# A change to a kernel

A Trainium2 kernel in Tile. Each change is traced through the code before it is run; then its result is given, and at the end why.

## The inputs

From the reference program:

~~~python
kernel_name = 'mk_conv_seq_d2_conv_nchw256_82dc86'
~~~

The reference program's inputs, by name, type and shape:

~~~text
x: float32 [2, 256, 64, 64]
L0_conv_conv_w: float32 [64, 256, 3, 3]
L0_conv_conv_b: float32 [64]
L0_conv_bn_gamma: float32 [64]
L0_conv_bn_beta: float32 [64]
L0_conv_bn_mean: float32 [64]
L0_conv_bn_var: float32 [64]
L0_conv_prelu_w: float32 [1]
L1_conv_g_w: float32 [128, 256]
L1_conv_g_b: float32 [128]
L1_conv_theta_w: float32 [128, 256]
L1_conv_theta_b: float32 [128]
L1_conv_phi_w: float32 [128, 256]
L1_conv_phi_b: float32 [128]
L1_conv_wf_w: float32 [1, 256]
L1_conv_wf_b: float32 [1]
L1_conv_wz_w: float32 [256, 128]
L1_conv_wz_b: float32 [256]
L1_conv_bn_gamma: float32 [256]
L1_conv_bn_beta: float32 [256]
L1_conv_bn_mean: float32 [256]
L1_conv_bn_var: float32 [256]
~~~

## The kernel

This version passes the check below. Parts that the changes do not touch are left out, as marked.

~~~python
from contextlib import ExitStack
import concourse.bass as bass
from concourse import mybir
from concourse.bass import ds, ts
from concourse.masks import make_identity
from concourse._compat import with_exitstack
F32 = mybir.dt.float32
BF16 = mybir.dt.bfloat16
I32 = mybir.dt.int32
U32 = mybir.dt.uint32
I16 = mybir.dt.int16
AF = mybir.ActivationFunctionType
ALU = mybir.AluOpType
AX = mybir.AxisListType
PSUM = bass.MemoryType.PSUM
DRAM = bass.MemoryType.DRAM
P = 128
HW = 64
N = HW * HW
CB = 512
NCB = N // CB
NT = N // P
CT = 2
CR = 64
CI = 128
G = 2
EPS = 1e-5
HALVINGS = 26
KB = 4
UN = 2 * CB
NU = N // UN
TINY = 2.0**-60
STEEP = 2.0**40
SLACK = 2.0**-8
SLACK_REL = 2.0**-14
CG = CI + 3
CS = 2 * CI + 1
TH = 16
NR = 16
AHEAD = 0.7
HH = HW // 2
PARTS = [(0, 17), (17, 33), (33, 49), (49, 64)]
def both_layers(tc, a, out):
    nc = tc.nc
    with ExitStack() as keep:
        flag = keep.enter_context(tc.tile_pool(name="flag", bufs=1))
        rows_i = flag.tile([1, 1], I32, name="rows_i")
        sparse_path(tc, a, out, rows_i)
        n = nc.values_load(
            rows_i[0:1, 0:1],
            min_val=0,
            max_val=1 << 16,
            skip_runtime_bounds_check_because="a count of rows",
        )
        with tc.If(n > 0):
            dense_path(
                tc, a["x"], a["conv_w"], a["vec0"], a["g_wt"], a["g_b"], a["theta_w"], a["phi_w"],
                a["vec_ci"], a["wz_wt"], a["vec1"], out,
            )
class Beside:
    def __init__(self):
        self.pieces, self.flows, self.now = [], [], 0.0
        self.busy = {"D": 0.0, "A": 0.0}
# ... lines 64 to 92 stand in the diff
        self.now += dt
        while self.pieces and self.pieces[0][0] <= self.now:
            self.pieces.pop(0)[1]()
        while self.go():
            pass
    def rest(self):
        while self.pieces:
            self.pieces.pop(0)[1]()
    def end(self):
        self.rest()
        while self.flows:
            if not self.go():
                self.now += 0.5
@with_exitstack
def sparse_path(ctx: ExitStack, tc, a, out, rows_i):
    nc = tc.nc
    x = a["x"]
    B = x.shape[0]
    const = ctx.enter_context(tc.tile_pool(name="const", bufs=1))
    xpool = ctx.enter_context(tc.tile_pool(name="xpool", bufs=1))
    one = ctx.enter_context(tc.tile_pool(name="one", bufs=1))
    room = ctx.enter_context(tc.tile_pool(name="room", bufs=1))
    work = ctx.enter_context(tc.tile_pool(name="work", bufs=2))
    small = ctx.enter_context(tc.tile_pool(name="small", bufs=1))
    dram = ctx.enter_context(tc.tile_pool(name="dram", bufs=1, space=DRAM))
    ps_sim = ctx.enter_context(tc.tile_pool(name="ps_sim", bufs=3, space=PSUM))
    ps_av = ctx.enter_context(tc.tile_pool(name="ps_av", bufs=2, space=PSUM))
    ctx.enter_context(tc.manual_schedule())
    wu = one.tile([P, CT * 15, CR], F32, name="wu", tag="wu")
    w_sb = wu[:, 0 : CT * 9].rearrange("p (k t) o -> p k t o", k=CT)
    for kc in range(CT):
        nc.scalar.dma_start(out=w_sb[:, kc], in_=a["conv_w"][ts(kc, P)])
    v0 = const.tile([P, 6], F32, name="v0")
    nc.scalar.dma_start(out=v0, in_=a["vec0"])
    xbs = one.tile([P, B, KB, CT * P], F32, name="xbs", tag="xb")
    xs = []
    for b in range(B):
        x_sb = xpool.tile([P, CT, N], F32, name=f"x_{b}")
        xv = x[b].rearrange("(k p) n -> p k n", p=P)
        for r0, r1 in PARTS:
            for kc in range(CT):
                cols = ds(r0 * HW, (r1 - r0) * HW)
                nc.sync.dma_start(out=x_sb[:, kc, cols], in_=xv[:, kc, cols])
        xs.append(x_sb)
    v1 = const.tile([P, 5, CT], F32, name="v1")
    nc.sync.dma_start(out=v1, in_=a["vec1"])
    vci = const.tile([P, 5], F32, name="vci")
    nc.sync.dma_start(out=vci, in_=a["vec_ci"])
    gw_sb = const.tile([P, CT, CG], F32, name="gw_sb")
    nc.sync.dma_start(out=gw_sb[:, :, 0:CI], in_=a["g_wt"].rearrange("(k p) o -> p k o", p=P))
    gb_sb = const.tile([P, CG], F32, name="gb_sb")
    nc.sync.dma_start(out=gb_sb[:, 0:CI], in_=a["g_b"].to_broadcast((P, CI)))
    wz_sb = const.tile([P, CT * P], F32, name="wz_sb")
    nc.sync.dma_start(out=wz_sb, in_=a["wz_wt"])
    tp = room.tile([P, 3, CT * P], F32, name="tp", tag="S6")
# ... lines 148 to 152 left out
    wb = tp[:, 2].rearrange("p (d o) -> p d o", d=2)
    wc = small.tile([P, CT, CI], F32, name="wc", tag="wc")
    def weights():
# ... lines 156 to 162 left out
        for d in range(2):
            nc.vector.tensor_copy(wb[:, d], vci[:, 2 + d : 3 + d].to_broadcast([P, CI]))
        for kc in range(CT):
            nc.vector.tensor_copy(wc[:, kc], b1[:, kc : kc + 1].to_broadcast([P, CI]))
# ... lines 167 to 185 left out
    us = wu[:, CT * 9 :].rearrange("p (d k y) o -> p d k y o", d=2, k=CT)
# ... lines 187 to 196 left out
    def combine(b, vs, part, engine, edge, between=lambda: None):
        r0, r1 = PARTS[part]
        xe = xs[b].rearrange("p k (h w d) -> p k h w d", w=HH, d=2)[:, :, r0:r1]
        x0, x1 = xe[:, :, :, :, 0], xe[:, :, :, :, 1]
        v = [t[:, :, r0:r1] for t in vs]
        for kc in range(CT):
            engine.tensor_tensor(
# ... lines 204 to 206 left out
        for kc in range(CT):
            engine.tensor_tensor(
# ... lines 209 to 212 left out
        for kc in range(CT):
            engine.tensor_tensor(out=v[1][:, kc], in0=x0[:, kc], in1=x1[:, kc], op=ALU.add)
        for kc in range(CT):
            engine.tensor_tensor(out=v[2][:, kc], in0=x1[:, kc], in1=x0[:, kc], op=ALU.subtract)
    def pairs(b):
        return [room.tile([P, CT, HW, HH], F32, name=f"v{j}_{b}", tag=f"S{j}") for j in range(4)]
    def conv(b, vs, beside, ahead):
        e = room.tile([P, NCB, CB], F32, name=f"e_{b}", tag=f"S{4 + b}")
        R = CB // HW
        for jp in range(NCB // 2):
            ahead(jp)
            ps = ps_sim.tile([P, 4, R * HH], F32, name=f"cv_{b}_{jp}", tag="sim")
            for j in (0, 3, 1, 2):
                for i, (dy, kc) in enumerate((dy, kc) for dy in (1, 0, 2) for kc in range(CT)):
                    for h in range(2):
                        r = R * (2 * jp + h)
                        r0, r1 = max(r, 1 - dy), min(r + R, HW + 1 - dy)
                        nc.tensor.matmul(
                            ps[ts(h, CR), j, (r0 - r) * HH : (r1 - r) * HH],
                            lhsT=taps(j, kc, dy),
                            rhs=vs[j][:, kc, r0 + dy - 1 : r1 + dy - 1],
# ... lines 234 to 240 left out
            y = work.tile([P, R * HH, 2], F32, name=f"y_{b}_{jp}", tag="wb")
            nc.vector.scalar_tensor_tensor(y[:, :, 0], ps[:, 0], s0, c[:, 0], ALU.mult, ALU.add)
            nc.vector.scalar_tensor_tensor(y[:, :, 1], ps[:, 3], ns0, c[:, 0], ALU.mult, ALU.add)
# ... lines 244 to 247 left out
            nc.vector.tensor_scalar(t, y, 0.0, prelu, ALU.min, ALU.mult)
# ... lines 249 to 252 left out
    def thresholds(b, e, beside):
        et = dram.tile([N, CR], F32, name=f"et_{b}")
# ... lines 255 to 267 left out
            sq = work.tile([P, 2, 4, CR], F32, name=f"sq_{b}_{jp}", tag="wb")
# ... lines 269 to 272 left out
        nc.vector.tensor_scalar(thr, d, 1.0 - SLACK_REL, -1.0 - SLACK, ALU.mult, ALU.add)
        nthr = small.tile([P, NT], F32, name=f"nthr_{b}", tag="nthr", bufs=2)
        nc.vector.tensor_scalar_mul(nthr, thr, -1.0)
        lim = small.tile([P, NT], F32, name=f"lim_{b}", tag="lim", bufs=2)
        nc.vector.tensor_scalar(lim, d, 1.5 * SLACK_REL, 1.0 + 1.5 * SLACK, ALU.mult, ALU.add)
        return et, thr, nthr, lim
# ... lines 279 to 283 left out
    def survey(b, e, thr, nthr, lim, beside):
        over = small.tile([P, NT // 2, NU], F32, name=f"over_{b}", tag="over")
        m8 = one.tile([P, NT // 2, NU * 8], F32, name=f"top_{b}", tag="top")
        for i in range(0, NT, 2):
            for q in range(NU):
# ... lines 289 to 303 left out
        nc.vector.tensor_tensor(tot, tot, lim.rearrange(two, d=2)[:, :, 0], ALU.is_le)
        nc.vector.tensor_scalar(flag[:, :, 0], tot, -1.0, 1.0, ALU.mult, ALU.add)
        nc.vector.tensor_tensor(
            m8, m8, thr.rearrange(two, d=2)[:, :, 1:2].to_broadcast([P, NT // 2, NU * 8]), ALU.is_gt
# ... lines 308 to 312 left out
    def listed(b, et, flag, got, beside, where):
        d = {}
        def counts():
            pp = ps_av.tile([P, 3, P], F32, name=f"pp_{b}", tag="av")
# ... lines 317 to 320 left out
            nc.vector.tensor_tensor_scan(run, onesq[:, 0:NT], pp[:, 1, 0:NT], 0.0, ALU.mult, ALU.add)
            nc.vector.tensor_scalar(left[:, b, 0:1], run[:, NT - 1 : NT], float(KB * P), None, ALU.is_gt)
# ... lines 323 to 326 left out
            nc.vector.tensor_scalar(keep, pp[0:NT, 2], -1.0, 2.0, ALU.mult, ALU.add)
# ... lines 328 to 332 left out
            nc.vector.scalar_tensor_tensor(lo, hi, -float(P), pos, ALU.mult, ALU.add)
            off = small.tile([P, NT], F32, name=f"off_{b}", tag="off")
            nc.vector.tensor_scalar(off, flag, -float(2 * N), float(2 * N), ALU.mult, ALU.add)
            nc.vector.tensor_add(lo, lo, off)
            om = room.tile([P, 2, N], BF16, name=f"om_{b}", tag="S6")
            ohl = om[:, 0].rearrange("p (t q) -> p t q", q=P)
            nc.vector.tensor_tensor(
                ohl,
                iota[:, None, :].to_broadcast([P, NT, P]),
                lo[:, :, None].to_broadcast([P, NT, P]),
# ... lines 343 to 345 left out
            nc.vector.tensor_tensor(
                ohh,
                iota[:, None, 0:KB].to_broadcast([P, NT, KB]),
                hi[:, :, None].to_broadcast([P, NT, KB]),
# ... lines 350 to 352 left out
            nc.vector.tensor_mul(val[:, :, 0], ohh, iota[:, 0:NT, None].to_broadcast([P, NT, KB]))
            nc.vector.tensor_scalar(val[:, :, 1], ohh, lane, None, ALU.mult)
            nc.vector.tensor_copy(val[:, :, 2], ohh)
            d.update(ohl=ohl, val=val, keep=keep, mask=om[:, 1])
        def keeping():
            kd = dram.tile([1, N], BF16, name=f"kd_{b}")
            nc.sync.dma_start(out=kd.rearrange("o (t p) -> (o t) p", p=P), in_=d["keep"])
            mask = d["mask"]
            nc.sync.dma_start(out=mask, in_=kd.to_broadcast((P, N)))
            got["mask"] = mask
        def numbers():
            ohl, val = d["ohl"], d["val"]
            pj = ps_av.tile([P, 3, KB], F32, name=f"pj_{b}", tag="av")
# ... lines 366 to 370 left out
            nc.vector.scalar_tensor_tensor(row, lst[:, 0], float(P), lst[:, 1], ALU.mult, ALU.add)
            idx = small.tile([P, KB], U32, name=f"idx_{b}", tag="idx")
            nc.vector.tensor_copy(idx, row)
            xb = xbs[:, b]
            eb = work.tile([P, KB, 2, CR], F32, name=f"eb_{b}", tag="wb")
# ... lines 376 to 378 left out
            for k in range(KB):
                at = bass.IndirectOffsetOnAxis(ap=idx[:, k : k + 1], axis=0)
                nc.gpsimd.indirect_dma_start(
                    out=xb[:, k],
# ... lines 383 to 385 left out
                    element_offset=b * N * CT * P,
                )
            d.update(lst=lst, xb=xb, eb=eb)
            keeping()
        def columns():
            xb, eb = d["xb"], d["eb"]
            nc.scalar.copy(eb[:, :, 1], eb[:, :, 0])
            pe = ps_av.tile([P, KB, P], F32, name=f"pe_{b}", tag="av")
            for k in range(KB):
                nc.tensor.transpose(pe[:, k], eb[:, k].rearrange("p d c -> p (d c)"), ident)
            ec = one.tile([P, KB, P], F32, name=f"ec_{b}", tag="ec")
            nc.scalar.copy(ec, pe)
            for k in range(KB):
                nc.scalar.mul(xb[:, k], xb[:, k], d["lst"][:, 2, k : k + 1])
            got.update(xb=xb, ec=ec)
# ... lines 401 to 403 left out
    def doubled(b, got, beside, at, gap):
        def part(ct, q):
            held = small.tile([P, 1], F32, name=f"held_{b}_{ct}_{q}", tag="held")
            nc.gpsimd.tensor_copy(held, beside.mark)
            xq = xs[b][:, ct, ts(q, UN)]
            nc.gpsimd.tensor_tensor(out=xq, in0=xq, in1=got["mask"][:, ts(q, UN)], op=ALU.mult)
        for q in range(NU):
            for ct in range(CT):
                beside.add(at + (CT * q + ct) * gap, lambda ct=ct, q=q: part(ct, q))
    def rows(b, e, got, beside, pace):
        mq = one.tile([P, KB, NU * 8], F32, name=f"mq_{b}", tag="mq")
        m8 = small.tile([P, KB, 8], F32, name=f"m8_{b}", tag="m8")
        zs = [room.tile([P, N], F32, name=f"z_{b}_{k}", tag=f"S{k}") for k in range(KB)]
        got.update(zs=zs)
        nbs = {}
        def one_unit(k, q):
            ps = unit(b, e, f"rw{k}", lambda h: got["ec"][ts(h, CR), k], q)
            nc.scalar.copy(zs[k][:, ts(q, UN)], ps)
            nc.vector.max(mq[:, k, ts(q, 8)], zs[k][:, ts(q, UN)])
        def threshold(k):
# ... lines 424 to 426 left out
            cs = small.tile([P, 8], F32, name=f"cs_{b}_{k}", tag="cs", bufs=2)
            nc.vector.tensor_tensor_scan(cs, onesq[:, 0:8], z8, -1.0, ALU.mult, ALU.add)
            nc.vector.tensor_mul(cs, cs, invk)
            tau = small.tile([P, 1], F32, name=f"tau_{b}_{k}", tag="tau", bufs=2)
            nc.vector.tensor_reduce(tau, cs, AX.X, ALU.max)
            nc.vector.tensor_tensor(left[:, b, 1 + k : 2 + k], z8[:, 7:8], tau, ALU.is_gt)
            nb = small.tile([P, 1], F32, name=f"nb_{b}_{k}", tag="nb", bufs=4)
            nc.vector.scalar_tensor_tensor(nb, tau, -1.0, m8[:, k, 0:1], ALU.mult, ALU.subtract)
            nbs[k] = nb
        def relu(k, q):
            z = zs[k][:, ts(q, UN)]
            if q % 2 == 0:
                nc.scalar.activation(z, z, AF.Relu, bias=nbs[k])
            else:
                nc.vector.tensor_scalar(z, z, nbs[k], 0.0, ALU.add, ALU.max)
        for k in range(KB):
            for q in range(NU):
                beside.add((k * NU + q) * pace, lambda k=k, q=q: one_unit(k, q))
            beside.add((k + 1) * NU * pace, lambda k=k: threshold(k))
            for q in range(NU):
                beside.add(((k + 1) * NU + q) * pace + 0.3, lambda k=k, q=q: relu(k, q))
    def attend(b, got, beside):
        xb, zs = got["xb"], got["zs"]
        for j in range(NCB):
            ps = ps_sim.tile([P, CT, CB], F32, name=f"av_{b}_{j}", tag="sim")
            for ct in range(CT):
                for k in range(KB):
                    nc.tensor.matmul(
                        ps[:, ct],
                        lhsT=xb[:, k, ts(ct, P)],
                        rhs=zs[k][:, ts(j, CB)],
                        start=(k == 0),
                        stop=(k == KB - 1),
                    )
                    beside.step(0.9)
            for ct in range(CT):
                dst = xs[b][:, ct, ts(j, CB)]
                nc.vector.scalar_tensor_tensor(dst, ps[:, ct], b1[:, ct : ct + 1], dst, ALU.add, ALU.add)
            beside.use("D", 1.4)
            beside.mark = dst[:, 0:1]
    def project(b, ga, m0, m1):
        ps = ps_av.tile([P, 3, CG], F32, name=f"g_{b}_{m0}", tag="av")
        for m in range(m0, m1):
            for kc in range(CT):
                nc.tensor.matmul(
                    ps[:, m - m0],
                    lhsT=xs[b][:, kc, ts(m, P)],
                    rhs=gw_sb[:, kc, :],
                    start=(kc == 0),
                    stop=(kc == CT - 1),
                )
# ... lines 478 to 501 stand in the diff
            nc.sync.dma_start(out=ov[:, ct, cols], in_=xc)
    class Ranked:
        def __init__(self, b, ga, R, at):
# ... lines 505 to 511 stand in the diff
            bs = ga[:, 0:R, CI]
            nc.vector.tensor_mul(t[:, 0], bs, bs)
            nc.vector.tensor_scalar(t[:, 0], t[:, 0], TINY * TINY, 2.0 * TINY, ALU.is_lt, ALU.mult)
            nc.vector.tensor_add(t[:, 0], t[:, 0], bs)
            for d, bits in ((1, 3), (2, 1), (3, 2)):
                nc.vector.tensor_scalar(
                    t[:, d].bitcast(I32), t[:, 0].bitcast(I32), -4, bits, ALU.bitwise_and, ALU.bitwise_or
                )
            nc.vector.tensor_copy(self.key, t[:, 3])
            self.bound = small.tile([P, 2, R], F32, name=f"bound_{b}", tag=f"bound{b}")
            nc.vector.tensor_tensor(self.bound[:, 0], t[:, 1], t[:, 2], ALU.min)
            nc.vector.tensor_tensor(self.bound[:, 1], t[:, 1], t[:, 2], ALU.max)
            nc.vector.tensor_scalar_mul(self.bound, self.bound, -STEEP)
            self.kb = self.at("kb", [P, R * P], F32)
            spread(f"k{b}", self.key, self.kb, 0, R)
            self.junk = self.at("junk", [P, 2, R * P], BF16)
            self.cnt = small.tile([P, R, 3], F32, name=f"cnt_{b}", tag=f"cnt{b}")
            nc.vector.memset(self.cnt[:, 0, 0:1], 0.0)
            self.rank = small.tile([P, R], U32, name=f"rank_{b}", tag=f"rank{b}")
            self.sg = dram.tile([R * P, CI + 2], F32, name=f"sg_{b}")
            self.tb = dram.tile([R * P + 1, CS], F32, name=f"tb_{b}")
            zero = work.tile([1, CS], F32, name=f"zero_{b}", tag="wb")
            nc.gpsimd.memset(zero, 0.0)
            nc.sync.dma_start(out=self.tb[0:1], in_=zero)
            self.a = small.tile([P, 2, NT], F32, name=f"a_{b}", tag=f"a{b}")
        def turn(self):
            nc.vector.tensor_copy(self.a[:, 0], self.ga[:, :, CI + 2])
            nc.vector.tensor_scalar_mul(self.a[:, 1], self.a[:, 0], -1.0)
        def above(self, t, on_act):
            kb, cnt = self.kb, self.cnt
            n = self.R * P
            for d, (c0, c1) in enumerate(((0, t * P), (t * P, n))):
                if c0 == c1:
                    continue
                if on_act:
                    nc.scalar.activation(
                        self.junk[:, 0, c0:c1], kb[:, c0:c1], AF.Sign, scale=STEEP,
                        bias=self.bound[:, d, t : t + 1], accum_out=cnt[:, t, d : d + 1],
                    )
                else:
                    nc.vector.tensor_scalar(
                        self.junk[:, 1, c0:c1], kb[:, c0:c1], self.key[:, t : t + 1], None,
                        (ALU.is_ge, ALU.is_gt)[d], ALU.add, accum_out=cnt[:, t, d : d + 1],
                    )
        def place(self, t, on_act):
            b, cnt = self.b, self.cnt
            nc.vector.scalar_tensor_tensor(
                self.junk[:, 1, ts(t, P)], self.kb[:, ts(t, P)], self.key[:, t : t + 1], low,
                ALU.is_equal, ALU.mult, accum_out=cnt[:, t, 2:3],
            )
            rk = small.tile([P, 1], F32, name=f"rk_{b}_{t}", tag="rk", bufs=2)
            nc.vector.tensor_add(rk, cnt[:, t, 0:1], cnt[:, t, 1:2])
            if on_act:
                nc.vector.tensor_scalar(rk, rk, 0.5, 0.5 * self.R * P, ALU.mult, ALU.add)
            nc.vector.tensor_tensor(self.rank[:, t : t + 1], rk, cnt[:, t, 2:3], ALU.add)
            nc.gpsimd.indirect_dma_start(
                out=self.sg,
                out_offset=bass.IndirectOffsetOnAxis(ap=self.rank[:, t : t + 1], axis=0),
                in_=self.ga[:, t, 0 : CI + 2],
                in_offset=None,
            )
        def load(self):
            b, R = self.b, self.R
            sv = self.sg.rearrange("(p t) c -> p t c", p=P)
# ... lines 576 to 582 stand in the diff
            b, R, tab = self.b, self.R, self.tab[h]
            if h == 0:
                self.kr = small.tile([P, R + 2], F32, name=f"kr_{b}", tag=f"kr{b}")
                nc.vector.memset(self.kr[:, R : R + 1], 1.0)
                nc.vector.tensor_scalar_mul(self.kr[:, R + 1 : R + 2], lane, float(R))
            nc.vector.tensor_copy(self.kr[:, ts(h, TH)], tab[:, :, CI + 1])
            nc.vector.tensor_mul(
                tab[:, :, CI + 1 : CS], tab[:, :, 0:CI], tab[:, :, CI : CI + 1].to_broadcast([P, TH, CI])
            )
        def sums(self, t0, t1):
            at = lambda t: self.tab[t // TH][:, t % TH]
            for t in range(max(1, t0), t1):
                nc.vector.tensor_add(at(t), at(t), at(t - 1))
        def before(self):
            self.po = ps_av.tile([P, CB], F32, name=f"po_{self.b}", tag="av")
            nc.tensor.matmul(self.po[:, 0:CS], lhsT=tri, rhs=self.tab[-1][:, TH - 1], start=True, stop=True)
        def raised(self, h):
            tv = self.tb[1 : self.R * P + 1].rearrange("(p t) c -> p t c", p=P)
            nc.vector.tensor_add(
                self.tab[h], self.tab[h], self.po[:, None, 0:CS].to_broadcast([P, TH, CS])
            )
            nc.sync.dma_start(out=tv[:, ts(h, TH)], in_=self.tab[h])
        def limits(self):
            self.lim = small.tile([P, 2], F32, name=f"lims_{self.b}", tag=f"lims{self.b}")
            nc.vector.tensor_scalar_mul(self.lim[:, 0:1], self.kr[:, 0:1], -1.0)
# ... lines 608 to 618 stand in the diff
            for t in range(4):
                nc.tensor.matmul(self.pk[:, t], lhsT=self.oh[:, ts(t, P)], rhs=self.kr, start=True, stop=True)
        def counts(self, i):
            b, R, pk = self.b, self.R, self.pk
            above = small.tile([P, 4, R], F32, name=f"above_{b}_{i}", tag="ohh")
            na = self.a[:, 1, ts(i, 4), None].to_broadcast([P, 4, R])
            nc.vector.tensor_tensor(above, pk[:, :, 0:R], na, ALU.is_gt)
            kf = small.tile([P, 4], F32, name=f"kf_{b}_{i}", tag="kf", bufs=2)
            nc.vector.tensor_reduce(kf, above, AX.X, ALU.add)
            nc.vector.tensor_mul(kf, kf, pk[:, :, R])
            nc.vector.tensor_tensor(self.k[:, ts(i, 4)], kf, pk[:, :, R + 1], ALU.add)
        def fetch(self, t):
            if t == 0:
                self.r = self.at("r", [P, TH, CS], F32)
            nc.gpsimd.indirect_dma_start(
                out=self.r[:, t % TH],
                out_offset=None,
                in_=self.tb,
                in_offset=bass.IndirectOffsetOnAxis(ap=self.k[:, t : t + 1], axis=0),
            )
        def taken(self, i, rest=None):
            b, r, mine = self.b, self.r, range(4 * i, 4 * i + 4)
            yield 0.0, "D", 1.1
            for t in mine:
                rt = r[:, t % TH]
# ... lines 644 to 650 stand in the diff
            for t in mine:
                if t + TH < NT:
                    self.fetch(t + TH)
            ps = ps.rearrange("p t c -> p (t c)")
            def scaled(yT):
                if rest is None:
                    nc.scalar.activation(yT, ps, AF.Identity, scale=1.0 / N)
                else:
# ... lines 659 to 665 stand in the diff
                    break
# ... lines 667 to 679 stand in the diff
            self.load()
            yield 8.0, "D", 2.4
            self.products(0)
            for h in range(1, R // TH):
                yield 0.0, "D", 2.4
# ... lines 685 to 704 stand in the diff
            for t in range(TH):
# ... lines 706 to 720 stand in the diff
        for q in range(NU):
            py = ps_sim.tile([P, UN], F32, name=f"py_{q}", tag="sim")
            for m in range(NR, NT):
                nc.scalar.activation(
                    f[:, m % 4, :], ab[:, ts(q, UN)], AF.Relu, bias=ga[:, m, CI : CI + 1]
                )
                for h in range(2):
                    nc.tensor.matmul(
                        py[:, ts(h, CB)],
                        lhsT=ga[:, m, 0:CI],
                        rhs=f[:, m % 4, ts(h, CB)],
                        start=(m == NR),
                        stop=(m == NT - 1),
                    )
                beside.step(1.75, A=1.16)
            beside.use("A", 1.1)
            nc.scalar.activation(rest()[:, ts(q, UN)], py, AF.Identity, scale=1.0 / N)
    def on_dve(out, x, f):
        nc.vector.tensor_scalar_mul(out, x, f)
    def on_pool(out, x, f):
        nc.gpsimd.tensor_scalar_mul(out, x, f)
    got = [{}, {}]
    beside = Beside()
    v = pairs(0)
    combine(0, v, 0, nc.vector, on_dve, tap_sums)
    s0 = const.tile([P, 1], F32, name="s0")
    b0 = const.tile([P, 1], F32, name="b0")
    nc.vector.tensor_scalar_add(s0, v0[:, 4:5], EPS)
    nc.scalar.activation(s0, s0, AF.Sqrt)
    nc.vector.reciprocal(s0, s0)
    nc.vector.tensor_mul(s0, s0, v0[:, 1:2])
    nc.vector.tensor_sub(b0, v0[:, 0:1], v0[:, 3:4])
    nc.vector.tensor_mul(b0, b0, s0)
    nc.vector.tensor_add(b0, b0, v0[:, 2:3])
    ns0 = const.tile([P, 1], F32, name="ns0")
    nc.vector.tensor_scalar_mul(ns0, s0, -1.0)
    prelu = v0[:, 5:6]
    combine(0, v, 1, nc.vector, on_dve)
    ident = const.tile([P, P], F32, name="ident")
    make_identity(nc, ident)
    onesq = const.tile([P, P], F32, name="onesq")
    nc.vector.memset(onesq, 1.0)
    tri = const.tile([P, P], F32, name="tri")
    nc.gpsimd.affine_select(
        out=tri, in_=onesq, pattern=[[1, P]], compare_op=ALU.is_gt, fill=0.0, base=0, channel_multiplier=-1
    )
    def counted(name, n, by_partition):
        t = const.tile([P, n], I32, name=f"{name}_i")
        nc.gpsimd.iota(t, pattern=[[0 if by_partition else 1, n]], base=0, channel_multiplier=int(by_partition))
        return t
    def as_f32(name, t, n):
        f = const.tile([P, n], F32, name=name)
        nc.vector.tensor_copy(f, t[:, 0:n])
        return f
    un_i = counted("un", P, False)
    iota = as_f32("iota", un_i, P)
    lane = as_f32("lane", counted("lane", 1, True), 1)
    low = const.tile([P, P], F32, name="low")
    nc.gpsimd.affine_select(
        out=low, in_=onesq, pattern=[[-1, P]], compare_op=ALU.is_gt, fill=0.0, base=0, channel_multiplier=1
    )
    invk = const.tile([P, 8], F32, name="invk")
    for k in range(8):
        nc.vector.memset(invk[:, k : k + 1], 1.0 / (k + 1))
    left = const.tile([P, B, 1 + KB], F32, name="left")
    last = len(PARTS) - 1
    e0 = conv(0, v, beside, lambda jp: combine(0, v, jp + 1, nc.vector, on_dve) if 0 < jp < last else None)
    beside.rest()
    v = pairs(1)
    t0 = thresholds(0, e0, beside)
    nc.gpsimd.tensor_copy(small.tile([P, 1], F32, name="held", tag="held"), t0[3][:, 0:1])
    for part in range(len(PARTS)):
        combine(1, v, part, nc.gpsimd, on_pool)
    beside.add(30.0, weights)
    beside.add(40.0, weight_products)
    beside.add(50.0, weight_biases)
    flag = survey(0, e0, *t0[1:], beside)
    listed(0, t0[0], flag, got[0], beside, 3.0)
    e1 = conv(1, v, beside, lambda jp: None)
    beside.rest()
    rows(0, e0, got[0], beside, 3.6)
    doubled(0, got[0], beside, 25.0, 8.0)
    t1 = thresholds(1, e1, beside)
    flag = survey(1, e1, *t1[1:], beside)
    beside.rest()
    listed(1, t1[0], flag, got[1], beside, 3.0)
    doubled(1, got[1], beside, 28.0, 6.0)
    attend(0, got[0], beside)
# ... lines 809 to 816 stand in the diff
            tag = rooms[b][name]
            return (room if tag[0] == "S" else one).tile(shape, dtype, name=f"{name}_{b}", tag=tag)
        return tile
    ga0 = room.tile([P, NT, CG], F32, name="ga_0", tag="S6")
    r0 = Ranked(0, ga0, NT, at(0))
    for m in range(0, NT, 3):
# ... lines 823 to 850 stand in the diff
        project(1, ga1, m, min(m + 3, NT))
# ... lines 852 to 870 stand in the diff
        pf, lhsT=onesq[:, 0:1], rhs=left.rearrange("p b k -> p (b k)"), start=True, stop=True
    )
    rows_f = small.tile([1, 1], F32, name="rows_f", tag="rows")
    nc.vector.tensor_reduce(rows_f, pf, AX.X, ALU.add)
    nc.vector.tensor_copy(rows_i, rows_f)
@with_exitstack
def dense_path(
    ctx: ExitStack,
    tc,
    x: bass.AP,
    conv_w: bass.AP,
    vec0: bass.AP,
    g_wt: bass.AP,
    g_b: bass.AP,
    theta_w: bass.AP,
    phi_w: bass.AP,
    vec_ci: bass.AP,
    wz_wt: bass.AP,
    vec1: bass.AP,
    out: bass.AP,
):
    nc = tc.nc
    B = x.shape[0]
    const = ctx.enter_context(tc.tile_pool(name="const", bufs=1))
    xpool = ctx.enter_context(tc.tile_pool(name="xpool", bufs=2))
    one = ctx.enter_context(tc.tile_pool(name="one", bufs=1))
    big = ctx.enter_context(tc.tile_pool(name="big", bufs=4))
    work = ctx.enter_context(tc.tile_pool(name="work", bufs=2))
    small = ctx.enter_context(tc.tile_pool(name="small", bufs=3))
    ps_sim = ctx.enter_context(tc.tile_pool(name="ps_sim", bufs=2, space=PSUM))
    ps_av = ctx.enter_context(tc.tile_pool(name="ps_av", bufs=3, space=PSUM))
    ps_fl = ctx.enter_context(tc.tile_pool(name="ps_fl", bufs=1, space=PSUM))
    w_sb = const.tile([P, CT, 9, 2, CR], F32, name="w_sb")
    for kc in range(CT):
        for d in range(2):
            nc.gpsimd.dma_start(out=w_sb[:, kc, :, d, :], in_=conv_w[ts(kc, P)])
    v0 = const.tile([P, 6], F32, name="v0")
    nc.scalar.dma_start(out=v0, in_=vec0)
    v1 = const.tile([P, 5, CT], F32, name="v1")
    nc.scalar.dma_start(out=v1, in_=vec1)
    vci = const.tile([P, 5], F32, name="vci")
    nc.scalar.dma_start(out=vci, in_=vec_ci)
    gw_sb = const.tile([P, CT, CI + 1], F32, name="gw_sb")
    nc.gpsimd.dma_start(out=gw_sb[:, :, 0:CI], in_=g_wt.rearrange("(k p) o -> p k o", p=P))
    gb_sb = const.tile([P, CI + 1], F32, name="gb_sb")
    nc.gpsimd.dma_start(out=gb_sb[:, 0:CI], in_=g_b.to_broadcast((P, CI)))
    th_sb = const.tile([P, CT * P], F32, name="th_sb")
    nc.gpsimd.dma_start(out=th_sb, in_=theta_w)
    ph_sb = const.tile([P, CT * P], F32, name="ph_sb")
    nc.gpsimd.dma_start(out=ph_sb, in_=phi_w)
    wz_sb = const.tile([P, CT * P], F32, name="wz_sb")
    nc.gpsimd.dma_start(out=wz_sb, in_=wz_wt)
    xs = []
    for b in range(B):
        x_sb = xpool.tile([P, CT, N], F32, name=f"x_{b}", tag="x")
        xv = x[b].rearrange("(k p) n -> p k n", p=P)
        for q in range(4):
            for kc in range(CT):
                nc.sync.dma_start(out=x_sb[:, kc, ts(q, N // 4)], in_=xv[:, kc, ts(q, N // 4)])
        xs.append(x_sb)
# ... lines 931 to 957 left out
    nc.vector.tensor_copy(wtb, vci[:, 2:3].to_broadcast([P, CI]))
    wpb = const.tile([P, CI], F32, name="wpb")
    nc.vector.tensor_copy(wpb, vci[:, 3:4].to_broadcast([P, CI]))
    wa = const.tile([P, CT, P], F32, name="wa")
    for kc in range(CT):
        pw = ps_av.tile([P, CB], F32, name=f"pw_{kc}", tag="av")
        nc.tensor.matmul(pw[:, 0:P], lhsT=th_sb[:, ts(kc, P)], rhs=wtb, start=True, stop=True)
        nc.vector.tensor_copy(wa[:, kc, :], pw[:, 0:P])
        pp = ps_av.tile([P, CB], F32, name=f"pp_{kc}", tag="av")
# ... lines 967 to 972 left out
    def conv(b):
        x4 = xs[b].rearrange("p k (h w) -> p k h w", w=HW)
        e = one.tile([P, N], F32, name=f"e_{b}", tag="e")
        R = CB // HW
        taps = [(1, 1)] + [(dy, dx) for dy in range(3) for dx in range(3) if (dy, dx) != (1, 1)]
        for j in range(NCB):
            ps = ps_av.tile([P, CB], F32, name=f"cv_{b}_{j}", tag="av")
            p3 = ps.rearrange("p (h w) -> p h w", w=HW)
            steps = [(kc, dy, dx) for dy, dx in taps for kc in range(CT)]
            for i, (kc, dy, dx) in enumerate(steps):
                r0, r1 = max(R * j, 1 - dy), min(R * j + R, HW + 1 - dy)
                c0, c1 = max(0, 1 - dx), min(HW, HW + 1 - dx)
                nc.tensor.matmul(
                    p3[:, r0 - R * j : r1 - R * j, c0:c1],
                    lhsT=w_sb[:, kc, 3 * dy + dx].rearrange("p d o -> p (d o)"),
                    rhs=x4[:, kc, r0 + dy - 1 : r1 + dy - 1, c0 + dx - 1 : c1 + dx - 1],
# ... lines 989 to 993 left out
            t = work.tile([P, CB], F32, name=f"t_{b}_{j}", tag="wb")
            nc.vector.tensor_scalar(t, y, 0.0, prelu, ALU.min, ALU.mult)
            nc.vector.scalar_tensor_tensor(e[:, ts(j, CB)], y, 0.0, t, ALU.max, ALU.add)
        return e
    def transposed(b):
        xT = one.tile([P, NT, CT * P], F32, name=f"xT_{b}", tag="xT")
        for i in range(0, NT, 2):
            ps = ps_av.tile([P, 2, CT, P], F32, name=f"tr_{b}_{i}", tag="av")
# ... lines 1002 to 1009 left out
    def similarity(b, e, i, copy):
        s = big.tile([P, N], F32, name=f"s_{b}_{i}", tag="big")
        for q in range(N // (2 * CB)):
# ... lines 1013 to 1023 left out
    def threshold(b, g, z, m8):
# ... lines 1025 to 1028 left out
        for t in range(G):
            nc.vector.tensor_tensor_scan(cs[:, t, :], ones, z8[:, t, :], -1.0, ALU.mult, ALU.add)
# ... lines 1031 to 1036 left out
        nc.vector.tensor_tensor(more, z8[:, :, 7], tau, ALU.is_gt)
# ... lines 1038 to 1052 left out
    def search(b, g, z, ntau):
        lo = small.tile([P, G], F32, name=f"lo_{b}_{g}", tag="lo", bufs=1)
        hi = small.tile([P, G], F32, name=f"hi_{b}_{g}", tag="hi", bufs=1)
        ja = big.tile([P, N], F32, name=f"ja_{b}_{g}", tag="big")
        jb = big.tile([P, N], F32, name=f"jb_{b}_{g}", tag="big")
        nc.vector.memset(lo, -1.0)
        nc.vector.memset(hi, 0.0)
        def tangent(at, root, f, tag):
# ... lines 1061 to 1063 left out
            for t in range(G):
# ... lines 1065 to 1067 left out
                nc.vector.tensor_scalar(
                    jb, z[t], at[:, t : t + 1], None, ALU.is_gt, ALU.add, accum_out=cnt[:, t : t + 1]
                )
            nc.vector.reciprocal(cnt, cnt)
            nc.vector.scalar_tensor_tensor(root, f, 1.0, cnt, ALU.subtract, ALU.mult)
# ... lines 1073 to 1076 left out
        with tc.For_i(0, HALVINGS, 1):
# ... lines 1078 to 1081 left out
            nc.vector.tensor_scalar(f, f, 1.0, 4.0, ALU.is_ge, ALU.mult)
# ... lines 1083 to 1086 left out
    def attend(b, xT, g, p, steps):
        for c in steps:
            ct, j = c % CT, c // CT
            ps = ps_av.tile([P, CB], F32, name=f"av_{b}_{g}_{c}", tag="av")
# ... lines 1091 to 1098 left out
            dst = xs[b][:, ct, ts(j, CB)]
            nc.vector.tensor_add(dst, ps, dst)
    def layer0(b):
# ... lines 1102 to 1104 left out
        for g in range(NT // G + 1):
            if last is not None:
# ... lines 1107 to 1109 left out
            if g < NT // G:
# ... lines 1111 to 1113 left out
                for t in range(G):
                    copy = nc.vector.tensor_copy if t == 0 else nc.scalar.copy
                    new.append(similarity(b, e, g * G + t, copy))
                    if last is not None:
# ... lines 1118 to 1122 left out
                if last is not None:
# ... lines 1124 to 1128 left out
    def layer1(b):
        x_sb = xs[b]
        ov = out[b].rearrange("(k p) n -> p k n", p=P)
        ga = one.tile([P, NT, CI + 1], F32, name=f"ga_{b}", tag="xT")
        ab = one.tile([P, N], F32, name=f"ab_{b}", tag="e")
        for j in range(NCB):
            ps = ps_av.tile([P, CB], F32, name=f"a_{b}_{j}", tag="av")
# ... lines 1136 to 1139 left out
            nc.scalar.copy(ab[:, ts(j, CB)], ps)
        for m in range(NT):
            ps = ps_av.tile([P, CB], F32, name=f"g_{b}_{m}", tag="av")
# ... lines 1143 to 1150 left out
            nc.vector.tensor_add(ga[:, m, :], ps[:, 0 : CI + 1], gb_sb)
        QB = 2 * CB
        for q in range(N // QB):
            py = ps_sim.tile([P, QB], F32, name=f"py_{b}_{q}", tag="sim")
            for m in range(NT):
                if m % 4 == 0:
                    f = big.tile([P, 4, QB], F32, name=f"f_{b}_{q}_{m}", tag="big")
                bm = ga[:, m, CI : CI + 1]
                if m % 2 == 0:
                    nc.scalar.activation(f[:, m % 4, :], ab[:, ts(q, QB)], AF.Relu, bias=bm)
                else:
                    nc.vector.tensor_scalar(f[:, m % 4, :], ab[:, ts(q, QB)], bm, 0.0, ALU.add, ALU.max)
                for h in range(2):
                    nc.tensor.matmul(
                        py[:, ts(h, CB)],
                        lhsT=ga[:, m, 0:CI],
# ... lines 1167 to 1170 left out
            for h in range(2):
                yT = work.tile([P, CB], F32, name=f"yT_{b}_{q}_{h}", tag="wa")
                nc.scalar.activation(yT, py[:, ts(h, CB)], AF.Identity, scale=1.0 / N)
                for ct in range(CT):
                    pz = ps_av.tile([P, CB], F32, name=f"pz_{b}_{q}_{h}_{ct}", tag="av")
                    nc.tensor.matmul(pz, lhsT=wz_sb[:, ts(ct, P)], rhs=yT, start=True, stop=True)
                    w = work.tile([P, CB], F32, name=f"w_{b}_{q}_{h}_{ct}", tag="wb")
# ... lines 1178 to 1223 left out
~~~

## The check

Each version is built for the chip and then run in the instruction-level simulator with its race detector on. The run must end, and the outputs must be finite and agree with the reference within bounds. A version can fail by a data race, a semaphore race, a deadlock, NaN or inf, wrong values, a read of memory that it has not written, or a refusal by the build. The simulator fills memory that was never written with NaN and refuses most reads of bytes that still belong to an earlier tile. Tile gives a tile its slot at its first write; tiles of one tag take their slots in the order in which the code first writes them, while other ready work may be reordered; a deadlock over slots is found when the kernel is built.

## Change 1, to the kernel above

~~~diff
--- before.py
+++ after.py
@@ -64,29 +64,30 @@
     def add(self, at, piece):
         self.pieces.append((at + self.now, piece))
         self.pieces.sort(key=lambda p: p[0])
-    def flow(self, pieces, first=False):
+    def flow(self, pieces, rank, after=None):
         delay, engine, cost = next(pieces)
-        self.flows.insert(0 if first else len(self.flows), [pieces, self.now + delay, engine, cost])
+        self.flows.append([rank, pieces, self.ended(after) + delay, engine, cost])
+        self.flows.sort(key=lambda f: f[0])
+    def ended(self, engine):
+        return max(self.now, self.busy.get(engine, 0.0))
     def use(self, engine, cost):
         if engine == "P":
             self.now += cost
         elif engine:
             self.busy[engine] = max(self.busy[engine], self.now - AHEAD) + cost
-    def go(self, patient=True):
-        moved = False
-        for f in list(self.flows):
-            pieces, ready, engine, cost = f
-            if patient and (ready > self.now or (engine in self.busy and self.busy[engine] > self.now + AHEAD)):
+    def go(self):
+        for f in self.flows:
+            rank, pieces, ready, engine, cost = f
+            if ready > self.now or self.busy.get(engine, 0.0) > self.now + AHEAD:
                 continue
             self.use(engine, cost)
             try:
-                delay, f[2], f[3] = next(pieces)
-                f[1] = self.now + delay
+                delay, f[3], f[4] = next(pieces)
+                f[2] = self.ended(engine) + delay
             except StopIteration:
                 self.flows.remove(f)
-            moved = True
-            break
-        return moved
+            return True
+        return False
     def step(self, dt, **used):
         for engine, cost in used.items():
             self.use(engine, cost)
@@ -478,24 +479,27 @@
         nc.vector.tensor_add(
             ga[:, m0:m1], ps[:, 0 : m1 - m0], gb_sb[:, None, :].to_broadcast([P, m1 - m0, CG])
         )
-    def spread(name, column, dst, t0, nt):
+    def as_row(name, column, t0, nt):
         pt = ps_av.tile([P, P], F32, name=f"pt_{name}_{t0}", tag="av")
         nc.tensor.transpose(pt[0:nt], column[:, t0 : t0 + nt], ident)
         row = work.tile([NT, P], F32, name=f"row_{name}_{t0}", tag="wb")
         nc.scalar.copy(row[0:nt], pt[0:nt])
         rd = dram.tile([1, nt * P], F32, name=f"rd_{name}_{t0}")
         nc.sync.dma_start(out=rd.rearrange("o (t p) -> (o t) p", p=P), in_=row[0:nt])
+        return rd
+    def spread(name, column, dst, t0, nt):
+        rd = as_row(name, column, t0, nt)
         nc.sync.dma_start(out=dst[:, ds(t0 * P, nt * P)], in_=rd.to_broadcast((P, nt * P)))
     def finish(b, cols, scaled, engine):
         ov = out[b].rearrange("(k p) n -> p k n", p=P)
-        yield 1.0, engine, 0.7
+        yield 0.3, engine, 0.7
         yT = work.tile([P, CB], F32, name=f"yT_{b}_{cols.start}", tag="wa")
         scaled(yT)
-        yield 1.6, "P", 1.8
+        yield 0.3, "P", 1.8
         pz = ps_sim.tile([P, CT, CB], F32, name=f"pz_{b}_{cols.start}", tag="sim")
         for ct in range(CT):
             nc.tensor.matmul(pz[:, ct], lhsT=wz_sb[:, ts(ct, P)], rhs=yT, start=True, stop=True)
-        yield 0.5, "D", 1.4
+        yield 0.4, "D", 1.4
         for ct in range(CT):
             xc = xs[b][:, ct, cols]
             nc.vector.scalar_tensor_tensor(xc, pz[:, ct], s1[:, ct : ct + 1], xc, ALU.mult, ALU.add)
@@ -505,7 +509,7 @@
             self.b, self.ga, self.R, self.at = b, ga, R, at
             self.key = ga[:, 0:R, CI + 1]
             self.next = self.placed = self.found = 0
-            self.placed_first = False
+            self.rank_of = (10, 0)[b]
         def keys(self):
             b, R, ga = self.b, self.R, self.ga
             t = small.tile([P, 4, R], F32, name=f"keys_{b}", tag=f"keys{b}")
@@ -576,7 +580,7 @@
             self.tab = [self.at(f"tab{h}", [P, TH, CS], F32) for h in range(R // TH)]
             for h in range(R // TH):
                 nc.sync.dma_start(out=self.tab[h][:, :, 0 : CI + 2], in_=sv[:, ts(h, TH)])
-            self.nxt = small.tile([P, 1], F32, name=f"nxt_{b}", tag="nxt")
+            self.nxt = small.tile([P, 1], F32, name=f"nxt_{b}", tag=f"nxt{b}")
             nc.vector.memset(self.nxt, -3.0e38)
             nc.sync.dma_start(out=self.nxt[0 : P - 1], in_=sv[1:P, 0, CI + 1 : CI + 2])
         def products(self, h):
@@ -608,11 +612,10 @@
             nc.vector.tensor_scalar_mul(self.lim[:, 1:2], self.nxt, -1.0)
             self.k = small.tile([P, NT], U32, name=f"k_{self.b}", tag=f"k{self.b}")
         def segments(self, i, ab):
+            a = ab(i)
             self.oh = work.tile([P, CB], F32, name=f"oh_{self.b}_{i}", tag="wb")
-            nc.vector.tensor_scalar(self.oh, ab[:, ts(i, CB)], self.lim[:, 0:1], None, ALU.is_gt)
-            nc.vector.scalar_tensor_tensor(
-                self.oh, ab[:, ts(i, CB)], self.lim[:, 1:2], self.oh, ALU.is_le, ALU.mult
-            )
+            nc.vector.tensor_scalar(self.oh, a, self.lim[:, 0:1], None, ALU.is_gt)
+            nc.vector.scalar_tensor_tensor(self.oh, a, self.lim[:, 1:2], self.oh, ALU.is_le, ALU.mult)
         def places(self, i):
             b, R = self.b, self.R
             self.pk = ps_av.tile([P, 4, R + 2], F32, name=f"pk_{b}_{i}", tag="av")
@@ -644,7 +647,7 @@
                 nc.vector.scalar_tensor_tensor(
                     rt[:, 0:CI], rt[:, 0:CI], self.a[:, 0, t : t + 1], rt[:, CI + 1 : CS], ALU.mult, ALU.add
                 )
-            yield 1.3, "P", 0.8
+            yield 0.3, "P", 0.8
             ps = ps_av.tile([P, 4, P], F32, name=f"yr_{b}_{i}", tag="av")
             for t in mine:
                 nc.tensor.transpose(ps[:, t % 4], r[:, t % TH, 0:CI], ident)
@@ -659,7 +662,7 @@
                     nc.vector.scalar_tensor_tensor(yT, ps, 1.0 / N, rest(i), ALU.mult, ALU.add)
             yield from finish(b, ds(i * CB, CB), scaled, "A" if rest is None else "D")
         def ranks(self, beside, engine, after):
-            on_act, n = engine == "A", self.R / NT
+            on_act, n, b = engine == "A", self.R / NT, self.b
             while self.next < self.R:
                 yield 0.0, engine, (4.0 if on_act else 4.7) * n
                 if self.next == self.R:
@@ -667,13 +670,13 @@
                 t = self.next
                 self.next += 1
                 self.above(t, on_act)
-                beside.flow(self.placing(t, on_act, (4.5 if on_act else 0.5) * n, beside, after), first=True)
-        def placing(self, t, on_act, delay, beside, after):
-            yield delay, "D", 0.7
+                beside.flow(self.placing(t, on_act, beside, after), -1 - b, engine)
+        def placing(self, t, on_act, beside, after):
+            yield 0.3, "D", 0.7
             self.place(t, on_act)
             self.placed += 1
             if self.placed == self.R:
-                beside.flow(after(), first=True)
+                beside.flow(after(), self.rank_of, "D")
         def chain(self, beside, ab, rest=None):
             R, b = self.R, self.b
             yield 0.0, None, 0.0
@@ -685,20 +688,17 @@
                 self.products(h)
             yield 0.0, "D", 0.3
             self.limits()
-            if self.placed_first:
-                beside.flow(self.finding(beside, ab), first=True)
             for i in range(R // 4):
                 yield 0.0, "D", 1.7
                 self.sums(4 * i, 4 * i + 4)
-            yield 0.5, "P", 0.5
+            yield 0.3, "P", 0.5
             self.before()
-            yield 0.0, "D", 0.0
+            yield 0.3, "D", 4.5
             self.raised(0)
             for h in range(1, R // TH):
                 yield 0.0, "D", 4.5
                 self.raised(h)
-            if not self.placed_first:
-                beside.flow(self.finding(beside, ab), first=True)
+            beside.flow(self.finding(beside, ab), self.rank_of, "D")
             yield 8.0, None, 0.0
             while self.found < NT // 4:
                 yield 1.0, None, 0.0
@@ -706,15 +706,15 @@
                 self.fetch(t)
             yield 6.5, None, 0.0
             for i in range(NT // 4):
-                beside.flow(self.taken(i, rest))
+                beside.flow(self.taken(i, rest), self.rank_of)
                 yield 4.3, None, 0.0
         def finding(self, beside, ab):
             for i in range(NT // 4):
                 yield 0.0, "D", 1.2
                 self.segments(i, ab)
-                yield 1.3, "P", 0.8
+                yield 0.3, "P", 0.8
                 self.places(i)
-                yield 1.0, "D", 0.9
+                yield 0.3, "D", 0.9
                 self.counts(i)
                 self.found += 1
     def by_pairs(ab, ga, f, rest, beside):
@@ -809,8 +809,8 @@
     beside.rest()
     rows(1, e1, got[1], beside, 1.6)
     rooms = [
-        {"kb": "S4", "tab0": "S4", "tab1": "S6", "r": "S3", "junk": "S5"},
-        {"kb": "wu", "tab0": "S4", "r": "S6", "junk": "xb"},
+        {"kb": "S4", "tab0": "S4", "tab1": "S6", "r": "S4", "junk": "S5"},
+        {"kb": "wu", "tab0": "S3", "r": "S3", "junk": "xb"},
     ]
     def at(b):
         def tile(name, shape, dtype):
@@ -823,28 +823,34 @@
         beside.step(2.4)
         project(0, ga0, m, min(m + 3, NT))
     beside.rest()
-    ab = [None, None]
-    def spread_a(b, ga, tag, tiles):
-        if ab[b] is None:
-            ab[b] = room.tile([P, N], F32, name=f"ab_{b}", tag=tag)
-        spread(f"a{b}", ga[:, :, CI + 2], ab[b], *tiles)
+    ab1 = []
+    def spread_a(ga, tiles):
+        if not ab1:
+            ab1.append(room.tile([P, N], F32, name="ab_1", tag="S1"))
+        spread("a1", ga[:, :, CI + 2], ab1[0], *tiles)
+    rows0, blocks0 = [], {}
+    def block0(i):
+        for j in range(i, min(i + 2, NT // 4)):
+            if j not in blocks0:
+                blocks0[j] = one.tile([P, CB], F32, name=f"ab_0_{j}", tag=("ec", "top")[j % 2])
+                nc.sync.dma_start(out=blocks0[j], in_=rows0[0][:, ts(j, CB)].to_broadcast((P, CB)))
+        return blocks0[i]
     def sorting0():
         yield 0.0, "D", 1.5
         r0.keys()
         r0.turn()
-        yield 9.0, None, 0.0
+        yield 8.0, None, 0.0
         for engine in "AD":
-            beside.flow(r0.ranks(beside, engine, lambda: r0.chain(beside, ab[0])))
+            beside.flow(r0.ranks(beside, engine, lambda: r0.chain(beside, block0)), -1)
     def sorting1():
-        yield 0.0, "D", 0.2
-        r1.turn()
-        yield 6.0, None, 0.0
+        yield 8.0, None, 0.0
         for engine in "AD":
-            beside.flow(r1.ranks(beside, engine, lambda: r1.chain(beside, ab[1], lambda i: rest()[:, ts(i, CB)])))
-    beside.flow(sorting0())
+            beside.flow(r1.ranks(beside, engine, lambda: r1.chain(beside, lambda i: ab1[0][:, ts(i, CB)], lambda i: rest()[:, ts(i, CB)])), 1)
+    beside.flow(sorting0(), 10)
     beside.step(0.0)
     attend(1, got[1], beside)
-    spread_a(0, ga0, "S3", (0, NT))
+    rows0.append(as_row("a0", ga0[:, :, CI + 2], 0, NT))
+    block0(0)
     ga1 = room.tile([P, NT, CG], F32, name="ga_1", tag="S0")
     r1 = Ranked(1, ga1, NR, at(1))
     for m in range(0, NT, 3):
@@ -852,19 +858,20 @@
         beside.step(2.6, D=0.55)
         for i in range(1, NU):
             if 8 * i <= m < 8 * i + 3:
-                spread_a(1, ga1, "S1", (8 * (i - 1), 8))
+                spread_a(ga1, (8 * (i - 1), 8))
         if NR + 2 <= m < NR + 5:
             beside.use("D", 1.3)
             r1.keys()
-    spread_a(1, ga1, "S1", (8 * (NU - 1), 8))
-    beside.flow(sorting1())
+            beside.flow(sorting1(), 0)
+    spread_a(ga1, (8 * (NU - 1), 8))
+    r1.turn()
     f = room.tile([P, 4, UN], F32, name="f", tag="S2")
     rests = []
     def rest():
         if not rests:
             rests.append(room.tile([P, N], F32, name="rest", tag="S5"))
         return rests[0]
-    by_pairs(ab[1], ga1, f, rest, beside)
+    by_pairs(ab1[0], ga1, f, rest, beside)
     beside.end()
     pf = ps_av.tile([1, B * (1 + KB)], F32, name="pf", tag="av")
     nc.tensor.matmul(
~~~

### Trace

**Step 1, the hunks.**
- `Beside`: flows carry a rank and are sorted by it. Ready times become `self.ended(engine) + delay`, and `go` takes the first ready flow in rank order.
- `as_row` is split from `spread`: PSUM tag `av`, work tag `wb`, a DRAM row.
- `finish`, `taken`, `finding`: shorter delays.
- `rank_of` is 10 for batch 0 and 0 for batch 1. `nxt` gets one tag per batch.
- `segments` asks for its block through `ab(i)`.
- `placing` runs at rank `-1 - b`. The chain runs at `rank_of`, and finding always follows `raised`.
- `rooms`: `r` of batch 0 goes to S4; `tab0` and `r` of batch 1 go to S3.
- `ab_0` becomes 2 KiB blocks in tags `ec` and `top`. `sorting1` starts inside the project loop, and `r1.turn()` moves after it.

**Step 2, sizes.** `[P, CB]` F32 is 2048 bytes. `ec` `[P, 4, 128]` is 2048, and `top` `[P, 16, 32]` is 2048. `tab0` and `r` are 16·257·4 = 16448 bytes; S3 held an `r` of that size before, and S4 a `tab0`. None of these tags grows.

**Step 3, blocks.** Does `block0` overwrite a block still in use? `block0(0)` makes blocks 0 (`ec`) and 1 (`top`). `segments(0)` reads block 0. `segments(1)` calls `block0(1)`, which writes block 2 into `ec` after that read. `segments(7)` is clipped by `min(i + 2, NT // 4)`. The last users of `ec_1` are the `rows(1)` pieces, drained by `beside.rest()`. `rows0` is filled before any chain can reach `segments`. This order holds.

**Step 4, S4, S3 and S6.** Batch 0 in S4: `kb` is last read by `place`, `tab0` is written in `load` after `placed == R`, and `r` is written in `fetch(0)` after `found` is 8, which follows `raised`. Batch 1 in S3: `z_1_3` ends with `attend(1)`, then `tab0`, then `r`. In S6, `tab1` must follow `as_row("a0", ga0...)`. By the end of `attend(1)` (57.6 on the model clock) few placements have been made, so `load` comes later.

**Step 5, moved reads.** `r1.keys()` runs at m = 18, when columns 0 to 20 of `ga1` exist and 16 are needed. `r1.turn()` comes at about 86; batch 1 first reads `a` in `counts`, after 16 rankings, their placements and an 8.0 delay. It is written first.

**Step 6, S5.** `junk` of batch 0 is S5 and `rest` is S5, in a pool with `bufs=1`. Every `place` of batch 0 writes `self.junk[:, 1, ...]`. `rest()` is first written after q = 0 of `by_pairs`. Are all 32 placements issued by then? Both `ranks` flows of batch 0 have rank -1, and `placing(0)` also has rank `-1 - 0 = -1`. The sort is stable, so `placing` stands behind the two `ranks` flows. Formerly it was inserted with `first=True`, ahead of them. Now a placement gets D only when the D ranking is not ready.

**Step 7, the clock through attend.** Time 0 is the start of `attend(1)`, step 0.9. Keys use D 1.5, then 8.0 passes, so rankings start at 9.0. A issues at 9.0, 12.6, 17.1, 20.7, 25.2, 28.8, 33.3, 36.9, 41.4, 45.0, 49.5, 53.1 and 57.6: 13. D, with 1.4 added every 7.2, issues at 9.0, 13.5, 19.8, 25.2, 31.5, 37.8, 43.2, 49.5 and 55.8: 9. Placements fit only near 12.6 and 42.3, where the D ranking is not ready but the gate `busy <= now + 0.7` is open: 2. D is busy to 61.8.

**Step 8, the project loop.** Eleven steps of 2.6 with D 0.55 each, and 1.3 at m = 18. A issues at 62.8, 68.0, 73.2, 78.4 and 83.6, reaching 18. D issues near 62.8, 68.0, 75.8 and 83.6, reaching 13. That is 31 ranked at 86.2 with D busy to about 88.15 and about 30 placements waiting.

**Step 9, by_pairs, q = 0.** Sixteen steps of 1.75 run from 86.2 to 114.2. At 87.95 A takes the 32nd ranking. The D `ranks` flow then spends its already yielded 4.7 and breaks on `self.next == self.R`, so D is busy to about 92.85. The n-th placement after that needs 92.85 + 0.7(n - 1) <= now + 0.7. At 114.2 the bound is 114.9, so 32 can be issued.

**Step 10, competitors.** `sorting1` is now flowed at 75.8, so `ranks` of batch 1 is live from about 86.2. Its A flow passes the gate at 98.45, 105.45 and 110.7, with placements ready near 101.3, 108.0 and 113.4, all at rank -2 ahead of batch 0. That makes 30 + 3 = 33 placements, and the 33rd would need D busy at 115.25 <= 114.9. So one batch 0 placement is still pending when `rest()[:, ts(q, UN)]` is written. Some gates (at 25.2, 36.0, 68.0, 86.2) are exact ties that rounding decides. Taking the tie at 36.0 the other way gives 29 waiting from about 93.9, which is also late. The margin is only a few tenths.

**Step 11, the consequence.** `rest`'s first write needs S5 free, but `junk_0` still has a write later in program order under `manual_schedule`. The activation on ScalarE waits for the release. That release waits for a `place` on VectorE whose batch's work, and the later `by_pairs` and PSUM traffic, stand behind it in the issued order. That is a slot cycle, found at the build.

**Step 12, av, sim and wb.** `oh_0` and `oh_1` together fill `wb`. Each `finding` flow issues `places(i)` before its next `segments`, so a third `oh` cannot precede both reads. `po_0` with `pk_1`, or `pk_0` with `yr_1`, fills both `av` slots. Starting `taken` flows 4.3 apart mostly prevents a third, though rank 10 flows can hold a tile while rank 0 uses D. This is a second possible slot cycle. Data hazards are ordered by tile tracking.

**Step 13, weighing.** No wrong bytes or values were found. The leading fault is S5 shared by `junk_0` and `rest` with batch 0 placements starved, and next the two-slot `av` tag. Both are deadlocks over slots. The hand count is close to its edge, so a pass stays plausible. Forecast: the build finds a deadlock.

Verdict before the run: it deadlocks (chance of passing: 46 in 100).

### Result

The version passed the check.

## Why change 1 passed

A near version deadlocked:

~~~text
DeadlockException: Deadlock detected!
Tile ab_0_2_2914 (needed by I-2915, InstDMACopy from kernel.py::836) is waiting for a slot of tag 'ec' of pool 'one' (bufs=1); all of that tag's slots are held by ab_0_0_2910.
Tile row_k1_0_3015 (needed by I-3016, InstTensorCopy from kernel.py::486) is waiting for a slot of tag 'wb' of pool 'work' (bufs=2); all of that tag's slots are held by row_a1_0_2958, row_a1_8_2995.
Tile g_1_27_3055 (needed by I-3056, InstMatmult from kernel.py::472) is waiting for a slot of tag 'av' of pool 'ps_av' (bufs=2); all of that tag's slots are held by pt_a1_16_3048, pt_k1_0_3013.
[cut]
~~~

From that version to this one:

~~~diff
--- before.py
+++ after.py
@@ -581,5 +581,5 @@
             for h in range(R // TH):
                 nc.sync.dma_start(out=self.tab[h][:, :, 0 : CI + 2], in_=sv[:, ts(h, TH)])
-            self.nxt = small.tile([P, 1], F32, name=f"nxt_{b}", tag="nxt")
+            self.nxt = small.tile([P, 1], F32, name=f"nxt_{b}", tag=f"nxt{b}")
             nc.vector.memset(self.nxt, -3.0e38)
             nc.sync.dma_start(out=self.nxt[0 : P - 1], in_=sv[1:P, 0, CI + 1 : CI + 2])
@@ -851,6 +851,5 @@
     attend(1, got[1], beside)
     rows0.append(as_row("a0", ga0[:, :, CI + 2], 0, NT))
-    for j in range(2):
-        block0(j)
+    block0(0)
     ga1 = room.tile([P, NT, CG], F32, name="ga_1", tag="S0")
     r1 = Ranked(1, ga1, NR, at(1))
~~~

The easiest place to break is tag `ec`, one slot shared by the even blocks. `block0(i)` writes blocks i and i+1, so the single `block0(0)` writes `ab_0_0` into `ec` and `ab_0_1` into `top`. Block 2 is requested only by `a = ab(i)` in `segments(1)`, after both reads of block 0 in `segments(0)`.

The near version looped `block0(j)` over `range(2)`. Its second call, `block0(1)`, requested block 2 before any `segments` had read block 0. The message says so: `ab_0_2_2914` waits for `ec`, held by `ab_0_0_2910`. That DMA stood on `nc.sync` ahead of the later row copies, which likely explains the held `wb` and `av` slots, and ahead of work that the reader of block 0 needs. The deciding rule, from the code and the message: with `bufs=1` under `manual_schedule`, the first write of a tag's next tile must not stand on its engine ahead of work that the last use of the former tile needs. The `nxt` rename also differs, but the printed message names no `nxt` tile; whether it is needed is not run.

S5 did not deadlock either. By the hand count, batch 0 has 30 placements left, three batch 1 placements intervene, and D admits 32 by 114.2, so one batch 0 placement may be issued after `rest()` is first written. That placement computes on VectorE from `kb`, `key` and `cnt`, all made by work issued before the `rest` activation, so VectorE can run it and release S5 while ScalarE waits.

On a chip. No chip run of this version is shown, and a pass in the simulator leaves that open.

The trace in hindsight. Step 10 holds on a recount. The A flow of batch 0 issues the 32nd ranking at 87.95, and its `while self.next < self.R` then ends it without another yield; only the D flow had a cost already yielded, as step 9 says. A is therefore open to batch 1 at 98.45, 105.45 and 110.7, which gives 33 placements against 32, and 29 + 3 against 31 in the other branch.

The counts of steps 7 to 9 hold on a recount. Step 11 went wrong: it took a late last use of `junk_0` for a cycle. A cycle also needs that `place` to wait for something behind the stalled ScalarE activation, and its code shows no such input. Step 13 rested its forecast on that cycle. Step 12's `av` cycle did not occur in this run. Step 3 closed the `ec` risk correctly, naming both blocks that `block0(0)` makes, but did not mark how narrow it is: one further call breaks it.

To carry over. When a prefetch helper writes block i and i+1 into one-slot tags, count the blocks each call makes and place every reuse after the last read of the block it replaces. When a last use may come after the next tile's first write, ask whether it needs anything queued behind that write before calling it a deadlock. In a hand-run cost scheduler, charge an exhausted generator only if it had already yielded its next cost.
